# A change to a kernel

A Trainium2 kernel in raw Bass. Each change is traced through the code before it is run; then its result is given, and at the end why.

## The kernel

This version passes the check below. Parts that the changes do not touch are left out, as marked.

~~~python
from contextlib import ExitStack
import numpy as np
import concourse.bass as bass
from concourse import mybir
P = 128
B, T, D = 8, 256, 1024
KT = D // P
H, G, HD = 32, 8, 32
HG = H // G
NKV = G * HD
NQKV = D + 2 * NKV
R = 16
LORA_SCALE = 2.0
E = 4
ER = E * R
EC = ER + E
FFN_SCALE = 4.0
T2 = 2 * T
PAIRS = B // 2
# ... lines 20 to 49 left out
    def at(name, shape, dt, offset):
        return nc.alloc_sbuf_tensor_at(name, shape, dt, offset=offset)
    return at
def fold_stage(nc, sem, at, ctx, wq, v_hi, v_lo, id_sb, idx_sb, ones, W, Wqkv, bias, lora_BT, ident, idx, idx2_sb, idx2,
               b_scratch, bb_scratch):
    st = Stage()
# ... lines 56 to 80 left out
    st.w_used, st.tile_done, st.id_landed, st.idx_landed = w_used, tile_done, id_landed, idx_landed
    st.b_used, st.bias_done, st.bp_stored, st.brow_stored = b_used, bias_done, bp_stored, brow_stored
    st.tile_lo, st.bp_done, st.brow_done, st.ones_set = tile_lo, bp_done, brow_done, ones_set
# ... lines 84 to 87 left out
    def sync(sp, ahead):
# ... lines 89 to 99 left out
        for j in range(CHUNKS):
# ... lines 101 to 105 left out
            else:
                ahead(sp)
# ... lines 108 to 120 left out
    def scalar(act, ahead):
# ... lines 122 to 130 left out
        for j in range(CHUNKS):
            if j == CHUNKS - 1:
                ahead(act, False)
# ... lines 134 to 145 left out
            else:
                ahead(act, True)
# ... lines 148 to 156 left out
    def vector(dve, ahead):
# ... lines 158 to 184 left out
        for j in range(CHUNKS):
            accumulate(j)
            if j == CHUNKS - 1:
                ahead(dve, False)
# ... lines 189 to 202 left out
            else:
                ahead(dve, True)
# ... lines 205 to 267 left out
    st.sync, st.gpsimd, st.scalar, st.vector, st.tensor = sync, gpsimd, scalar, vector, tensor
    return st
# ... lines 270 to 296 left out
STEPS = 2 * G
N = PAIRS * STEPS
LAST = N - STEPS
def work(n, part):
    if n >= N:
        return
    for w in WORK[n % STEPS][part]:
# ... lines 304 to 306 left out
        if p < PAIRS:
# ... lines 308 to 318 left out
def attend_stage(nc, sem, at, ctx, wq, v_hi, v_lo, id_sb, idx_sb, ones, nmax, nmax_parts, before, ahead, xT, lora_A, b_scratch,
# ... lines 320 to 323 left out
    st = Stage()
    x = at("x_hl", [P, KT, 2, T2], F32R, R0)
    x_raw = at("x_raw", [P, KT, 2, T2], F32, R0)
    p_sum = at("p_sum", [P, HG * T], F32, R1)
    u_stack = at("u_stack", [98, T2], F32R, R1 + 10240)
    b_stack = at("b_stack", [98, NQKV], F32R, R1 + 12288)
    a_raw = at("a_raw", [P, 2, KT, R], F32, R1 + 18432)
    u_tok = at("u_tok", [P, TILES, 2, R], F32, R1 + 19456)
    k_stack = at("k_stack", [98, 2, G, T], F32R, R2)
    q_stack = at("q_stack", [98, QS, 2, HG, T], F32R, R2 + 16384)
    probs = at("probs", [P, KK, HG * T], F32, R2 + 40960)
    v_sb = [at("v_sb0", [P, 2, KK, G, HD], F32, R1 + 6144), at("v_sb1", [P, 2, KK, G, HD], F32, R2 + 49152)]
    nmax_rows = at("nmax_rows", [16, 2, P], F32, R2 + 53248)
    o_sb = [at("o_sb0", [P, 2, T], F32, R1 + 4096), at("o_sb1", [P, 2, T], F32, R2 + 54272)]
    den_sb, rden_sb = at("den_sb", [P, P], F32, R2 + 56320), at("rden_sb", [P, P], F32, R2 + 56832)
    psP = ctx.enter_context(nc.psum_tensor("psP", [P, 2, 512], F32))
    psS = ctx.enter_context(nc.psum_tensor("psS", [P, 2, 512], F32))
    psT = ctx.enter_context(nc.psum_tensor("psT", [P, 2, 512], F32))
    psO = ctx.enter_context(nc.psum_tensor("psO", [P, 2, T], F32))
    psM = ctx.enter_context(nc.psum_tensor("psM", [P, 512], F32))
    x_landed = [sem(f"x_landed{k}") for k in range(KT)]
    x_hi_done, x_lo_done, x_used = sem("x_hi_done"), sem("x_lo_done"), sem("x_used")
    x_lo_pool = sem("x_lo_pool")
    a_landed, a_hi_done, a_lo_done = sem("a_landed"), sem("a_hi_done"), sem("a_lo_done")
    filled, b_landed = sem("filled"), sem("b_landed")
    proj_done, proj_act, proj_dve = sem("proj_done"), sem("proj_act"), sem("proj_dve")
    r_added = sem("r_added")
    half_hi = sem("half_hi")
    k_dup = [sem(f"k_dup{j}") for j in range(2)]
    q_dup = [sem(f"q_dup{j}") for j in range(QS)]
    q_first = sem("q_first")
    s_done, s_max = sem("s_done"), sem("s_max")
    nmax_hi, nmax_lo = sem("nmax_hi"), sem("nmax_lo")
    turned, rows_done = sem("turned"), sem("rows_done")
    rows_landed = [sem(f"rows_landed{i}") for i in range(2)]
    st_done, exp_done = sem("st_done"), sem("exp_done")
    sum_done, pv_done, o_copied = sem("sum_done"), sem("pv_done"), sem("o_copied")
    den_landed, rden_done, rden_stored = sem("den_landed"), sem("rden_done"), sem("rden_stored")
# ... lines 362 to 367 stand in the diff
    def where(n):
        s = n % STEPS
        return n // STEPS, s // 2, s % 2, (n // 2) % QS
    def bank(p, u):
        return unit(p, u) % 2
    def factor(c, low):
        i = (NKV + V0 + low * R) if c == 0 else (1 - low) * R
        return slice(i, i + R)
    def pair_rows(scratch, p):
        return scratch[2 * p:2 * p + 2].rearrange("b h g t -> (b h g t)").rearrange("(p i) -> p i", i=P)
    def load_den(sp, p):
        for i in range(2):
            sp.wait_ge(o_stored[i], 32 * G * (p + 1))
        sp.dma_start(den_sb[:], pair_rows(den_scratch, p)).then_inc(den_landed, 16)
    def invert(dve, p):
        dve.wait_ge(den_landed, 16 * (p + 1))
        if p:
            dve.wait_ge(rden_stored, 16 * p)
        dve.reciprocal(rden_sb[:], den_sb[:]).then_inc(rden_done, 1)
    def store_rden(sp, p):
        sp.wait_ge(rden_done, p + 1)
        sp.dma_start(pair_rows(rden_scratch, p), rden_sb[:]).then_inc(rden_stored, 16)
    def load_x(sp, p, k):
        if p:
            sp.wait_ge(x_used, KT * (p - 1) + k + 1)
        elif k < KT - 1:
            sp.wait_ge(before.w_used, k + 1)
        else:
            sp.wait_ge(before.tile_done, CHUNKS * KT)
        sp.dma_start(both(x_raw[:, k, 1]), xT[2 * p:2 * p + 2, :, k].rearrange("b p t -> p b t")).then_inc(x_landed[k], 16)
    def split_x_hi(act, p, k):
        act.wait_ge(x_landed[k], 16 * (p + 1))
        nc.scalar.activation(x[:, k, 0], x_raw[:, k, 1], ACT.Copy).then_inc(x_hi_done, 1)
    def split_x_lo(engine, p, k, done):
        engine.wait_ge(x_hi_done, KT * p + k + 1)
        engine.tensor_tensor(x[:, k, 1], x_raw[:, k, 1], f(x[:, k, 0]), ALU.subtract).then_inc(done, 1)
    def x_split(pe, p, k):
        by_pool = list(X_LO_POOL.values())
# ... lines 406 to 437 left out
    def sync(sp):
# ... lines 439 to 454 left out
        def step(n):
            p, s = n // STEPS, n % STEPS
            more = n < N and p + 1 < PAIRS
            if 1 <= n <= N:
# ... lines 459 to 466 left out
            ahead.sync(sp, n, 0)
# ... lines 468 to 475 left out
            if p and n < N and s == 5:
                load_den(sp, p - 1)
            if p and n < N and s == 7:
                store_rden(sp, p - 1)
# ... lines 480 to 483 left out
                double(*unit_)
            if more and s == 13:
                load_b(p + 1)
            ahead.sync(sp, n, 1)
        sp.wait_ge(before.bp_stored, 32 * CHUNKS)
        sp.wait_ge(before.brow_stored, 16 * CHUNKS)
        load_b(0)
        double(0, "k0")
        for half in range(2):
            if half == 0:
                sp.wait_ge(half_hi, SEQ_QK.index("q0") + 1)
            else:
                sp.wait_ge(proj_act, read_unit(0, "q0") + 1)
            sp.dma_start(f(q_stack[64:96, 0, :, 2 * half:2 * half + 2]), f(q_stack[0:32, 0, :, 2 * half:2 * half + 2])
                         ).then_inc(q_dup[0] if half else q_first, 16)
        double(0, "q1")
        for n in range(N + 3):
            step(n)
    def gpsimd(pool):
        def load_a(p):
            for c in range(2):
                slot = pool.value_load(idx_sb[0:1, 2 * p + c:2 * p + c + 1], min_val=0, max_val=31)
                pool.dma_start(a_raw[:, c], lora_A[bass.ds(slot, 1)].rearrange("s p k r -> p (s k) r")
                               ).then_inc(a_landed, 16)
        pool.wait_ge(before.w_used, 6)
        load_a(0)
        pool.memset(u_tok[:], 0.0).then_inc(filled, 1)
        pool.wait_ge(filled, 1)
        pool.memset(f(u_stack[96:98]), -1.0).then_inc(filled, 1)
        pool.wait_ge(filled, 2)
        pool.wait_ge(before.bias_done, CHUNKS)
        pool.memset(f(k_stack[96:98]), 1.0).then_inc(filled, 1)
        for n in range(N):
            p, s = n // STEPS, n % STEPS
            if s == 1 and p + 1 < PAIRS:
                pool.wait_ge(a_lo_done, p + 1)
                load_a(p + 1)
            for hp in range(2):
# ... lines 522 to 529 stand in the diff
                split_x_lo(pool, p + 1, X_LO_POOL[s + 2], x_lo_pool)
            ahead.gpsimd(pool, n + 2)
    def scalar(act):
        def copy_t(p):
            act.wait_ge(proj_done, unit(p, "t") + 1)
            nc.scalar.activation(u_stack[0:32], psP[0:32, bank(p, "t")], ACT.Copy, scale=LORA_SCALE)
            nc.scalar.activation(u_stack[32:64], psP[0:32, bank(p, "t")], ACT.Copy, scale=LORA_SCALE).then_inc(proj_act, 1)
        def copy_heads(p, u, to):
            act.wait_ge(proj_done, unit(p, u) + 1)
            for h in range(HG):
                ins = nc.scalar.activation(to(h), both(psP[32 * h:32 * h + 32, bank(p, u)]), ACT.Copy)
                if h == 1:
                    ins.then_inc(half_hi, 1)
            ins.then_inc(proj_act, 1)
        def copy_k(p, j):
            if p:
                act.wait_ge(st_done, TILES * (STEPS * (p - 1) + 8 * (j + 1)))
            copy_heads(p, f"k{j}", lambda i: k_stack[0:32, :, 4 * j + i])
        def copy_q(p, g):
            slot, read_by = (G * p + g) % QS, 2 * (G * p + g - QS) + 1
            if read_by >= 0:
                act.wait_ge(st_done, TILES * (read_by + 1))
            copy_heads(p, f"q{g}", lambda h: q_stack[0:32, slot, :, h])
        def copy_v(p, t):
            c = t // 2
            act.wait_ge(proj_dve, read_unit(p, f"v{t}") + 1)
            if p >= 2:
                act.wait_ge(pv_done, STEPS * (p - 1))
            nc.scalar.activation(v_sb[p % 2][:, c, t % 2],
                                 psP[:, bank(p, f"v{t}"), c * V0:c * V0 + NKV].rearrange("p (g d) -> p g d", g=G),
                                 ACT.Copy).then_inc(proj_act, 1)
        def evacuate(p, u):
            if u == "t":
                copy_t(p)
            elif u[0] != "r":
                {"k": copy_k, "q": copy_q, "v": copy_v}[u[0]](p, int(u[1]))
        def exp(n, i):
            act.wait_ge(st_done, TILES * n + i + 1)
# ... lines 568 to 576 left out
        def step(n):
            p, s = n // STEPS, n % STEPS
            more = n < N and p + 1 < PAIRS
# ... lines 580 to 582 left out
            if 1 <= n <= N:
                act.wait_ge(turned, n)
                nc.scalar.activation(nmax_rows[:, (n - 1) % 2], psM[0:16, 0:P], ACT.Copy).then_inc(rows_done, 1)
            if 2 <= n <= N + 1:
# ... lines 587 to 598 left out
            if 2 <= n <= N + 1:
# ... lines 600 to 608 left out
            ahead.scalar(act, n)
# ... lines 610 to 612 left out
        for n in range(N + 3):
            step(n)
    def vector(dve):
        def lows(p, u, to, hi):
            for h in range(HG):
# ... lines 618 to 646 left out
        def maxima(n, i):
            hp, qt = i // 2, i % 2
            dve.wait_ge(s_done, TILES * n + i + 1)
            dve.tensor_reduce(nmax[:, n % 2, 2 * hp:2 * hp + 2, qt], psS[:, i % 2].rearrange("p (h k) -> p h k", h=2),
# ... lines 651 to 658 left out
        def step(n):
            p, s = n // STEPS, n % STEPS
            more = n < N and p + 1 < PAIRS
            if n < N:
# ... lines 663 to 672 left out
            ahead.vector(dve, n, 0)
            if n < N:
# ... lines 675 to 679 left out
            if p and n < N and s == 6:
                invert(dve, p - 1)
# ... lines 682 to 691 left out
            ahead.vector(dve, n, 1)
# ... lines 693 to 695 left out
        for n in range(N + 3):
            step(n)
    def tensor(pe):
        def free(p, u):
# ... lines 700 to 707 left out
            else:
                pe.wait_ge(before.tile_lo, CHUNKS * KT)
# ... lines 710 to 720 left out
        def project(p, u, first, end):
# ... lines 722 to 725 left out
            for k in range(first, end):
                for n_, (w, part) in enumerate(((0, 0), (0, 1), (1, 0))):
                    mm = pe.matmul(out, wq[:, i, w, k * P:(k + 1) * P], x[:, k, part],
                                   start=(k == 0 and n_ == 0), stop=False)
# ... lines 730 to 755 left out
        def low_rank_v(p, c):
            free(p, f"r{c}")
            for t in range(2):
                toks = slice(c * T + t * P, c * T + (t + 1) * P)
# ... lines 760 to 762 left out
        def run_work(n, part):
            for p, u, first, end in work(n, part):
                start_unit(p, u, first, end)
            ahead.tensor(pe, n, part)
# ... lines 767 to 775 left out
        def scores(n, i):
            p, g, c, slot = where(n)
            hp, qt = i // 2, i % 2
# ... lines 779 to 792 left out
            for j in range(2):
                mm = pe.matmul(psS[:, i % 2, j * T:(j + 1) * T], q_stack[0:96, slot, c, 2 * hp + j, qt * P:(qt + 1) * P],
                               k_stack[0:96, c, g], start=True, stop=True)
            mm.then_inc(s_done, 1)
        def scores_t(n, i):
            p, g, c, slot = where(n)
            hp, kt = i // 2, i % 2
# ... lines 800 to 803 left out
            pe.matmul(psT[:, kt], k_stack[0:98, c, g, kt * P:(kt + 1) * P],
                      q_stack[0:98, slot, c, 2 * hp:2 * hp + 2].rearrange("p h t -> p (h t)"),
                      start=True, stop=True).then_inc(st_done, 1)
        def outputs(n):
# ... lines 808 to 813 left out
            for kt in range(KK):
                for h in range(HG):
                    pe.matmul(psO[HD * h:HD * h + HD, 0], v_sb[p % 2][:, c, kt, g], probs[:, kt, h * T:(h + 1) * T],
                              start=(kt == 0), stop=(kt == KK - 1))
            pe.wait_ge(sum_done, 2 * (n + 1))
            for h in range(HG):
                mm = pe.matmul(psO[HD * h:HD * h + HD, 1], ones[:], p_sum[:, h * T:(h + 1) * T], start=True, stop=True)
# ... lines 821 to 826 left out
        def step(n):
            if n < N:
# ... lines 829 to 831 left out
            if n >= 3:
                outputs(n - 3)
            if 1 <= n <= N:
                turn(n - 1)
            if 2 <= n <= N + 1:
                scores_t(n - 2, 0)
                scores_t(n - 2, 1)
            if n < N:
                scores(n, 2)
                scores(n, 3)
            run_work(n, 1)
            if 2 <= n <= N + 1:
                scores_t(n - 2, 2)
                scores_t(n - 2, 3)
        for u in ("v0", "v1", "v2", "v3", "t", "k0", "q0", "q1"):
            start_unit(0, u, 0, KT)
        for n in range(N + 3):
            step(n)
    st.ahead_sync, st.ahead_scalar, st.ahead_vector = ahead_sync, ahead_scalar, ahead_vector
    st.sync, st.gpsimd, st.scalar, st.vector, st.tensor = sync, gpsimd, scalar, vector, tensor
    st.load_den, st.invert, st.store_rden = load_den, invert, store_rden
    return st
def finish_stage(nc, sem, at, ctx, wq, id_sb, idx_sb, before, ahead, xT, oT, rden_scratch, Wo, cond2, RA, ffn_B, outT):
    RAW, SPLIT = 4, 2
    YT = KT // 2
    ROWS = 2 * KT
    CH = 6
    LASTP = PAIRS - 1
    ROWS_HI = {14: [0], 15: [1], 16: [2, 3], 17: [4], 18: [5]}
    ROWS_LO = {(15, 0): [0], (15, 1): [1], (16, 1): [2, 3], (17, 1): [4], (18, 1): [5]}
    ROWS_MULT = {(16, 0): 0, (16, 1): 1, (17, 1): 2, (18, 0): 3, (18, 1): 4}
    ROWS_LOAD = {13: range(4), 16: range(4, 6)}
    WO_LOAD = {1: [0], 2: [1], 3: [2], 4: [3], 5: [4], 6: [5], 7: [6], 8: [7]}
    WO_FREE = ["q1", "q1", "q1", "q2", "q3", "k1", "q4", "q5"]
    WO_SPLIT = {3 + k: k for k in range(KT)}
    FIRST_TILES = {place: m for m, place in enumerate([(12, 0), (12, 1), (13, 0), (13, 1), (14, 0), (14, 1), (15, 0)])}
    st = Stage()
    wo_raw = at("wo_raw", [P, KT, 2, D], F32, WQ)
# ... lines 870 to 875 stand in the diff
    x_even = at("x_even", [P, YT, 2, 2, T], F32, R0 + 6400)
    x_odd = [at(f"x_odd{j}", [P, 2, 2, T], F32, offset)
             for j, offset in enumerate((R0 + 30976, R0 + 35072, R2 + 52736, R2 + 35584))]
    cond_at = [R1 + 6400, R1 + 10496, R1 + 14592, E0]
    cond_raw = [at(f"cond_raw{i}", [P, D], F32, offset) for i, offset in enumerate(cond_at)]
    cond_lo = [at(f"cond_lo{i}", [P, D], F32R, offset) for i, offset in enumerate(cond_at)]
    cond_hi = at("cond_hi", [P, SPLIT, D], F32R, R0 + 22784)
    y_sb = [at(f"y_sb{j}", [P, 2, T], F32, offset) for j, offset in enumerate(cond_at)]
    g_sb = at("g_sb", [EC, D], F32, R2 + 31488)
    fb_raw = at("fb_raw", [P, D], F32, R2 + 35584)
    fb_stack = at("fb_stack", [P, D], F32R, R2 + 39680)
    g_t = [at(f"g_t{c}", [P, KT, EC], F32, R2 + 43776 + 2176 * c) for c in range(2)]
    gated = [at(f"gated{c}", [P, 2, P], F32, R2 + 43776 + 2176 * c) for c in range(2)]
    mid = [at(f"mid{c}", [P, 2, EC], F32, R2 + 44800 + 2176 * c) for c in range(2)]
    gated_hi, gated_lo = at("gated_hi", [P, 2, T], F32R, R2 + 48128), at("gated_lo", [P, 2, T], F32R, R2 + 50176)
    shift, gate, losses = (at(name, [P, 2, E], F32, R2 + 52224 + 32 * i) for i, name in enumerate(("shift", "gate", "losses")))
    top, gsum = (at(name, [P, 2], F32, R2 + 52320 + 32 * i) for i, name in enumerate(("top", "gsum")))
    beats = at("beats", [P, 2, E, E], F32, R2 + 52384)
    psW = ctx.enter_context(nc.psum_tensor("psW", [P, 2, 512], F32))
    psG = ctx.enter_context(nc.psum_tensor("psG", [P, 2, 512], F32))
    psY = ctx.enter_context(nc.psum_tensor("psY", [P, 2, 512], F32))
    psX = ctx.enter_context(nc.psum_tensor("psX", [P, 2, 512], F32))
    wo_landed = [sem(f"wo_landed{i}") for i in range(KT)]
    wo_hi_done, wo_lo_done = sem("wo_hi_done"), sem("wo_lo_done")
    const_landed, fb_landed = sem("const_landed"), sem("fb_landed")
    o_landed = [sem(f"o_landed_{c}") for c in range(2)]
    x_landed = [sem(f"x2_landed{m}") for m in range(KT)]
    o_normal, o_hi_done, o_lo_done = sem("o_normal"), sem("o_hi_done"), sem("o_lo_done")
    wo_done, x2_done = sem("wo_done"), sem("x2_done")
    cond_landed = [sem(f"cond_landed{i}") for i in range(RAW)]
    cond_hi_done, cond_lo_done, cond_used = sem("cond_hi_done"), sem("cond_lo_done"), sem("cond_used")
    ra_hi_done, ra_lo_done = sem("ra_hi_done"), sem("ra_lo_done")
    fb_hi_done, fb_lo_done = sem("fb_hi_done"), sem("fb_lo_done")
    g_copied = sem("g_copied")
    gt_done, gt_copied = sem("gt_done"), sem("gt_copied")
    mid_done = sem("mid_done")
    chain = sem("chain")
    shifted, gate_exp = sem("shifted"), sem("gate_exp")
    gated_done, gated_turned = sem("gated_done"), sem("gated_turned")
    gated_hi_done, gated_lo_done = sem("gated_hi_done"), sem("gated_lo_done")
    y_done, y_added = sem("y_done"), sem("y_added")
    z_done, z_copied, z_added = sem("z_done"), sem("z_copied"), sem("z_added")
    stored = sem("stored")
    def tile(p, m):
        return KT * (p + 1) + m
    HALF = tile(LASTP, KT - 1)
    TILES_OF = [KT * (n + 1) if n < 2 else tile(n // 2 + 1, 0) for n in range(B - 2)] + [HALF + 1, HALF + 2]
    def two(ap):
        return ap.rearrange("p c t -> p (c t)")
    def x_two(p, j):
        return x_odd[j][:] if p % 2 else x_even[:, j]
    def x_tile(p, m):
        return x_two(p, m // 2)[:, m % 2]
    def o_part(n, part):
        if n < 2:
# ... lines 931 to 947 stand in the diff
        s = n - LAST
        if part == 0:
            if s == -2:
                sp.wait_ge(before.proj_done, unit(PAIRS - 1, "v3") + 1)
# ... lines 952 to 957 stand in the diff
            sp.dma_start(wo_raw[:, k, 1], Wo[k * P:(k + 1) * P]).then_inc(wo_landed[k], 16)
        if s == 11:
            sp.wait_ge(before.x_used, KT * (PAIRS - 1) + 6)
            for m in range(4):
                load_x(sp, 0, m)
        if s == 12:
            sp.wait_ge(before.proj_done, PAIRS * NS)
            sp.dma_start(ra_raw[:], RA).then_inc(const_landed, 16)
            for m in range(4, KT):
# ... lines 967 to 972 stand in the diff
                sp.wait_ge(y_added, KT * p + m + 1)
                sp.dma_start(outT[2 * p:2 * p + 2, :, m].rearrange("b p t -> p b t"), x_tile(p, m)).then_inc(stored, 16)
        def store_two(n, j):
# ... lines 976 to 991 stand in the diff
                    load_o(sp, n)
            store(p - 1)
            if p < LASTP:
                sp.wait_ge(stored, 16 * KT * p)
                for m in range(KT):
                    load_x(sp, p + 1, m)
        for n, j in ((B - 2, 0), (B - 2, 1), (B - 2, 2), (B - 1, 0), (B - 2, 3), (B - 1, 1), (B - 1, 2), (B - 1, 3)):
            if n == B - 2:
                sp.wait_ge(z_added, j + 1)
            else:
                sp.wait_ge(y_added, KT * LASTP + j + 1)
            store_two(n, j)
        sp.wait_ge(stored, 16 * (KT * LASTP + 2 * YT))
    def load_cond(pool, n, ks):
        slot = pool.value_load(idx_sb[0:1, n:n + 1], min_val=0, max_val=7)
        for k in ks:
            if KT * n + k >= RAW:
                pool.wait_ge(cond_used, KT * n + k - RAW + 1)
            pool.dma_start(cond_raw[k % RAW][:], cond2[bass.ds(slot, 1), k].rearrange("s p d -> (s p) d")
# ... lines 1011 to 1017 stand in the diff
            x = x_two(LASTP, j)[:, :, 0]
            pool.tensor_tensor(x, x, y_sb[j][:], ALU.add).then_inc(z_added, 1)
    def normalise(dve, n, ks=slice(0, KT), done=True):
        dve.wait_ge(o_landed[n % 2], 16 * (HG + 1) * (n // 2 + 1))
        ins = dve.tensor_tensor(o_land(n)[:, ks], o_land(n)[:, ks], rden_land(n)[:, ks], ALU.mult)
        if done:
            ins.then_inc(o_normal, 1)
    def scale_hi(act, n):
        act.wait_ge(o_normal, n + 1)
        nc.scalar.activation(o_part(n, 0), o_land(n), ACT.Copy).then_inc(o_hi_done, 1)
    def scale_lo(dve, n, ks=slice(0, KT), done=True):
        dve.wait_ge(o_hi_done, n + 1)
        ins = dve.tensor_tensor(o_part(n, 1)[:, ks], o_land(n)[:, ks], f(o_part(n, 0)[:, ks]), ALU.subtract)
        if done:
            ins.then_inc(o_lo_done, 1)
    def residual(dve, i):
        if i < tile(1, 0):
            p, m = 0, i % KT
            x, w = x_tile(p, m)[:, i // KT], psW[:, i % 2, 0:T]
        elif i < HALF:
            p, m = i // KT - 1, i % KT
            x, w = two(x_tile(p, m)), psW[:, i % 2]
        else:
            p, m = LASTP, KT - 1
            x, w = x_tile(p, m)[:, i - HALF], psW[:, i % 2, 0:T]
        if i < KT or tile(1, 0) <= i <= HALF:
            dve.wait_ge(x_landed[m], 16 * (p + 1))
        dve.wait_ge(wo_done, i + 1)
        dve.tensor_tensor(x, x, w, ALU.add).then_inc(x2_done, 1)
    def w_o_tile(pe, i, m, o, n, ks=range(KT)):
        out = psW[:, i % 2, 0:n]
        if ks[0] == 0 and i >= 2:
            pe.wait_ge(x2_done, i - 1)
        for k in ks:
            for j, (w, part) in enumerate(((0, 0), (0, 1), (1, 0))):
                mm = pe.matmul(out, wq[:, k, w, m * P:(m + 1) * P], o(part, k),
                               start=(k == 0 and j == 0), stop=(k == KT - 1 and j == 2))
        if ks[-1] == KT - 1:
            mm.then_inc(wo_done, 1)
    def one_tile(pe, n, m, ks=range(KT)):
        if n == 0 and m < 2:
            pe.wait_ge(wo_lo_done, KT)
            pe.wait_ge(o_lo_done, 1)
            pe.wait_ge(before.proj_act, PAIRS * NR - 1 + m)
            pe.wait_ge(before.proj_dve, PAIRS * NR - 1 + m)
        w_o_tile(pe, KT * n + m, m, lambda part, k: o_part(n, part)[:, k], T, ks)
    def pair_tile(pe, p, m, ks=range(KT)):
        w_o_tile(pe, tile(p, m), m, lambda part, k: two(o_split[p % 2][:, part, k]), T2, ks)
    def half_tile(pe, c, ks=range(KT)):
        w_o_tile(pe, HALF + c, KT - 1, lambda part, k: o_split[LASTP % 2][:, part, k, c], T, ks)
# ... lines 1068 to 1076 left out
    def cond_row(pe, r):
        n, k = r // KT, r % KT
        pe.wait_ge(cond_lo_done, r + 1)
        if k == 0:
            if n == 0:
                pe.wait_ge(ra_lo_done, 1)
                pe.wait_ge(before.s_max, 4 * N)
            else:
                pe.wait_ge(g_copied, n)
        for i, (a, w) in enumerate(((ra_hi, cond_hi[:, r % SPLIT]), (ra_hi, cond_lo[r % RAW]),
                                    (ra_lo, cond_hi[:, r % SPLIT]))):
            for half in range(2):
                mm = pe.matmul(psG[0:EC, half], a[:, k], w[:, half * 512:(half + 1) * 512],
                               start=(k == 0 and i == 0), stop=(k == KT - 1 and i == 2))
        mm.then_inc(cond_used, 1)
    def ahead_scalar(act, n):
        s = n - LAST
        if s in WO_SPLIT:
            k = WO_SPLIT[s]
            act.wait_ge(wo_landed[k], 16)
            nc.scalar.activation(wq[:, k, 0], wo_raw[:, k, 1], ACT.Copy).then_inc(wo_hi_done, 1)
        if s == 2:
            scale_hi(act, 0)
        if s == 13:
            act.wait_ge(const_landed, 16)
            nc.scalar.activation(ra_hi[:], ra_raw[:], ACT.Copy).then_inc(ra_hi_done, 1)
        for r in ROWS_HI.get(s, ()):
            cond_row_hi(act, r)
        if s == 15:
            scale_hi(act, 1)
    def ahead_vector(dve, n, part):
        s = n - LAST
        if part == 1 and s in (1, 2):
            normalise(dve, 0, slice(KT // 2 * (s - 1), KT // 2 * s), s == 2)
        if part == 1 and s in (3, 4):
            scale_lo(dve, 0, slice(KT // 2 * (s - 3), KT // 2 * (s - 2)), s == 4)
        m = FIRST_TILES.get((s, 0) if part else (s - 1, 1))
        if m is not None:
            residual(dve, m)
        if part == 1 and s == 13:
            dve.wait_ge(ra_hi_done, 1)
            dve.tensor_tensor(ra_lo[:], ra_raw[:], f(ra_hi[:]), ALU.subtract).then_inc(ra_lo_done, 1)
        if part == 1 and s == 14:
            normalise(dve, 1)
        if part == 1 and s == 17:
            residual(dve, KT - 1)
        for r in ROWS_LO.get((s, part), ()):
            cond_row_lo(dve, r)
        if part == 0 and s == 16:
            scale_lo(dve, 1)
    def ahead_gpsimd(pool, n):
        s = n - LAST
        if s in WO_SPLIT:
            k = WO_SPLIT[s]
            pool.wait_ge(wo_hi_done, k + 1)
            pool.tensor_tensor(wq[:, k, 1], wo_raw[:, k, 1], f(wq[:, k, 0]), ALU.subtract).then_inc(wo_lo_done, 1)
        if s == 13:
# ... lines 1134 to 1141 stand in the diff
            one_tile(pe, 0, m)
        if (n - LAST, part) in ((16, 0), (17, 0)):
            one_tile(pe, 0, KT - 1, range(4) if n - LAST == 16 else range(4, KT))
        if (n - LAST, part) == (18, 1):
            pe.wait_ge(o_lo_done, 2)
            one_tile(pe, 1, 0, range(4))
        r = ROWS_MULT.get((n - LAST, part))
        if r is not None:
            cond_row(pe, r)
    def turned_at(n):
        return psY if n % 2 else psX
    def scalar(act):
        def gates(n):
            act.wait_ge(shifted, n + 1)
            nc.scalar.activation(gate[:], shift[:], ACT.Exp).then_inc(gate_exp, 1)
        def gated_part(n):
            act.wait_ge(gated_turned, n + 1)
            nc.scalar.activation(gated_hi[:, n % 2], psX[:, n % 2, 0:T], ACT.Copy, scale=FFN_SCALE).then_inc(gated_hi_done, 1)
        def copy_g(n):
            act.wait_ge(cond_used, KT * (n + 1))
            nc.scalar.activation(g_sb[:], psG[0:EC].rearrange("p a b -> p (a b)"), ACT.Copy).then_inc(g_copied, 1)
        def turn_copies(n):
            for half in range(2):
                act.wait_ge(gt_done, 2 * n + half + 1)
                nc.scalar.activation(g_t[n % 2][:, 4 * half:4 * half + 4],
                                     turned_at(n)[:, half, 0:4 * EC].rearrange("p (k e) -> p k e", k=4),
                                     ACT.Copy).then_inc(gt_copied, 1)
        def first():
            cond_row_hi(act, 6)
            cond_row_hi(act, 7)
            act.wait_ge(fb_landed, 32)
            nc.scalar.activation(fb_stack[:], fb_raw[:], ACT.Copy).then_inc(fb_hi_done, 1)
            copy_g(0)
            cond_row_hi(act, KT)
            turn_copies(0)
            cond_row_hi(act, KT + 1)
        def second():
            gates(0)
# ... lines 1180 to 1214 left out
        act.wait_ge(before.pv_done, N)
        act.wait_ge(before.o_copied, N)
        first()
        second()
        for p in range(1, PAIRS):
# ... lines 1220 to 1233 left out
    def vector(dve):
        def gates(n):
            done = [0]
            middle = psX[:, n % 2, 0:2 * EC].rearrange("p (t e) -> p t e", t=2)
            logit = mid[n % 2][:, :, ER:EC]
# ... lines 1239 to 1241 left out
                dve.wait_ge(chain, CH * n + done[0] + 1)
            dve.wait_ge(mid_done, n + 1)
            dve.tensor_reduce(top[:], middle[:, :, ER:EC], AX.X, ALU.max)
            step(dve.tensor_copy(mid[n % 2][:], middle))
            dve.tensor_tensor(shift[:], logit, top[:].unsqueeze(2).to_broadcast([P, 2, E]), ALU.subtract).then_inc(shifted, 1)
            for i in range(E):
                if i:
                    ins = dve.tensor_tensor(beats[:, :, i, 0:i], logit[:, :, 0:i], logit[:, :, i:i + 1].to_broadcast([P, 2, i]),
                                            ALU.is_lt)
                if i < E - 1:
                    ins = dve.tensor_tensor(beats[:, :, i, i + 1:E], logit[:, :, i:i + 1].to_broadcast([P, 2, E - 1 - i]),
                                            logit[:, :, i + 1:E], ALU.is_ge)
            step(ins)
            step(dve.tensor_reduce(losses[:], beats[:].rearrange("p t i j -> p t j i"), AX.X, ALU.add))
            dve.wait_ge(gate_exp, n + 1)
            step(dve.scalar_tensor_tensor(gate[:], losses[:], 1.5, gate[:], ALU.is_lt, ALU.mult))
            step(dve.tensor_reduce(gsum[:], gate[:], AX.X, ALU.add))
            step(dve.reciprocal(gsum[:], gsum[:]))
            assert done[0] == CH
            for t in range(2):
                for copy in range(2):
                    ins = dve.scalar_tensor_tensor(gated[n % 2][:, t, copy * ER:(copy + 1) * ER].rearrange("p (e r) -> p e r", e=E),
                                                   mid[n % 2][:, t, 0:ER].rearrange("p (e r) -> p e r", e=E), gsum[:, t:t + 1],
                                                   gate[:, t].unsqueeze(2).to_broadcast([P, E, R]), ALU.mult, ALU.mult)
            ins.then_inc(gated_done, 1)
        def gated_part(n):
            dve.wait_ge(gated_hi_done, n + 1)
            dve.scalar_tensor_tensor(gated_lo[:, n % 2], psX[:, n % 2, 0:T], FFN_SCALE, f(gated_hi[:, n % 2]),
                                     ALU.mult, ALU.subtract).then_inc(gated_lo_done, 1)
        def add_y(p, m):
            dve.wait_ge(y_done, KT * p + m + 1)
            x = two(x_tile(p, m))
            dve.tensor_tensor(x, x, psY[:, m % 2], ALU.add).then_inc(y_added, 1)
        def add_last(j):
            dve.wait_ge(y_done, KT * LASTP + j + 1)
            x = x_two(LASTP, j)[:, :, 1]
            dve.tensor_tensor(x, x, last_bank(j).rearrange("p (m t) -> p m t", m=2), ALU.add).then_inc(y_added, 1)
        def first():
            cond_row_lo(dve, 6)
# ... lines 1281 to 1287 stand in the diff
            cond_row_lo(dve, KT + 1)
        def second():
            residual(dve, KT + 1)
            gates(0)
            for m in range(KT):
                if m > 1:
                    residual(dve, KT + m)
                if m < 6:
# ... lines 1296 to 1301 stand in the diff
                cond_row_lo(dve, ROWS + r)
            gates(1)
        def pair(p):
            a, b = 2 * p, 2 * p + 1
            for m in range(KT - 1):
                residual(dve, tile(p, m))
                if m < 2:
                    gated_part(a - 2 + m)
                for r in range(2 * m + 2, 2 * m + 4):
                    cond_row_lo(dve, ROWS * p + r)
                if 2 <= m < 6:
                    add_y(p - 1, 2 * m - 4)
                    add_y(p - 1, 2 * m - 3)
                if p < LASTP and m in (1, 2):
                    normalise(dve, a + m + 1)
                if p < LASTP and m in (5, 6):
                    scale_lo(dve, a + m - 3)
            residual(dve, tile(p, KT - 1))
            if p < LASTP:
                for r in range(2):
                    cond_row_lo(dve, ROWS * (p + 1) + r)
                gates(a)
                gates(b)
        first()
        second()
        for p in range(1, PAIRS):
            pair(p)
        gates(B - 2)
        residual(dve, HALF + 1)
        gated_part(B - 2)
        gates(B - 1)
        gated_part(B - 1)
        for j in range(YT):
            add_last(j)
    def tensor(pe):
        def turn_g(n):
            if n == 0:
                pe.wait_ge(before.o_copied, N)
# ... lines 1340 to 1342 left out
            for half in range(2):
                for k in range(4):
                    kk = 4 * half + k
                    mm = pe.transpose(turned_at(n)[:, half, k * EC:(k + 1) * EC], g_sb[:, kk * P:(kk + 1) * P],
# ... lines 1347 to 1374 left out
        def y_two(n, j, out, done):
            for m in (2 * j, 2 * j + 1):
                for i, g in enumerate((gated_hi, gated_lo)):
                    if m == 0:
                        pe.wait_ge(gated_lo_done if i else gated_hi_done, n + 1)
                    mm = pe.matmul(out[:, m % 2 * T:(m % 2 + 1) * T], fb_stack[:, m * P:(m + 1) * P], g[:, n % 2],
# ... lines 1381 to 1402 left out
        def pair(p):
            a, b = 2 * p, 2 * p + 1
            pe.wait_ge(o_lo_done, b + 1)
# ... lines 1406 to 1408 left out
                    turn_g(a)
                    pair_tile(pe, p, m, range(4, KT))
                else:
                    pair_tile(pe, p, m)
                cond_row(pe, ROWS * p + 2 * m)
                cond_row(pe, ROWS * p + 2 * m + 1)
                if m < 2:
                    turn_gated(a - 2 + m)
                elif m < 6:
                    y_tile(p - 1, 2 * m - 4)
                    y_tile(p - 1, 2 * m - 3)
            if p < LASTP:
                pair_tile(pe, p, KT - 1, range(4))
                cond_row(pe, ROWS * p + 14)
                cond_row(pe, ROWS * p + 15)
                pair_tile(pe, p, KT - 1, range(4, KT))
                turn_g(b)
                middle(a)
                middle(b)
        first()
        second()
        for p in range(1, PAIRS):
            pair(p)
        half_tile(pe, 0)
        cond_row(pe, ROWS * LASTP + 14)
        cond_row(pe, ROWS * LASTP + 15)
        middle(B - 2)
        half_tile(pe, 1, range(4))
        turn_g(B - 1)
        half_tile(pe, 1, range(4, KT))
        middle(B - 1, range(1))
        turn_gated(B - 2)
        middle(B - 1, range(1, 2))
        for j in range(YT):
            y_two(B - 2, j, z_bank(j), z_done)
        turn_gated(B - 1)
        for j in range(YT):
            if j >= 2:
# ... lines 1447 to 1453 stand in the diff
def build(nc, a, outT):
    oT = nc.dram_tensor("o_scratch", (B, P, G, T), F32).ap()
    den_scratch = nc.dram_tensor("den_scratch", (B, HG, G, T), F32).ap()
    rden_scratch = nc.dram_tensor("rden_scratch", (B, HG, G, T), F32).ap()
    b_scratch = nc.dram_tensor("b_scratch", (2, P, NQKV), F32).ap()
    bb_scratch = nc.dram_tensor("bb_scratch", (2, NQKV), F32).ap()
    with ExitStack() as outer:
        def sem(name):
            return outer.enter_context(nc.semaphore(name))
        at = placer(nc)
        wq = at("wq", [P, NB, 2, D], F32R, WQ)
        v_hi, v_lo = at("v_hi", [P, KT, VC], F32R, VW), at("v_lo", [P, KT, NKV], F32R, VW + KT * VC * 4)
        id_sb = at("id_sb", [P, P], F32, SMALL)
        idx_a, idx_c = at("idx_a", [1, B], I32, SMALL + 512), at("idx_c", [1, B], I32, SMALL + 544)
        ones = at("ones", [P, HD], F32, SMALL + 608)
        nmax = at("nmax", [P, 2, HG, 2], F32, SMALL + 736)
        nmax_parts = at("nmax_parts", [P, 2, 2 * HG * 2], F32R, SMALL + 800)
        ahead = Stage()
        with ExitStack() as ctx:
            fold = fold_stage(nc, sem, at, ctx, wq, v_hi, v_lo, id_sb, idx_a, ones, a["W"], a["Wqkv"], a["bias"], a["lora_BT"],
                              a["ident"], a["itok_A"], idx_c, a["itok_C"], b_scratch, bb_scratch)
        with ExitStack() as ctx:
            attend = attend_stage(nc, sem, at, ctx, wq, v_hi, v_lo, id_sb, idx_a, ones, nmax, nmax_parts, fold, ahead, a["xT"],
                                  a["lora_A"], b_scratch, bb_scratch, oT, den_scratch, rden_scratch)
        with ExitStack() as ctx:
            finish = finish_stage(nc, sem, at, ctx, wq, id_sb, idx_c, attend, ahead, a["xT"], oT, rden_scratch, a["Wo"], a["cond2"],
                                  a["RA"], a["ffn_B"], outT)
        with nc.Block() as block:
            @block.sync
            def _(sp):
                fold.sync(sp, attend.ahead_sync)
                attend.sync(sp)
                finish.sync(sp)
            @block.gpsimd
            def _(pool):
                fold.gpsimd(pool)
                attend.gpsimd(pool)
                finish.gpsimd(pool)
# ... lines 1492 to 1506 left out
def kernel(x, itok_B_0_23, itok_B_3_7, L0_cond_W, L0_cond_b, L0_cond_lora_As, L0_cond_lora_Bs, L0_attn_w_q,
# ... lines 1508 to 1515 left out
    arrays = {
# ... lines 1517 to 1520 left out
        "bias": np.asarray(L0_cond_b).reshape(KT, P).T,
# ... lines 1522 to 1526 left out
        "RA": tiles(np.concatenate([np.asarray(L0_ffn_A).reshape(ER, D), np.asarray(L0_ffn_router_w)], axis=0).T),
        "ffn_B": np.swapaxes(np.asarray(L0_ffn_B), 1, 2).reshape(ER, D),
# ... lines 1529 to 1536 left out
    outT = nc.dram_tensor("outT", (B, P, KT, T), F32, kind="ExternalOutput").ap()
# ... lines 1538 to 1540 left out
    return np.ascontiguousarray(out.transpose(0, 3, 2, 1).reshape(B, T, D))
~~~

## The check

Each version is built for the chip and then run in the instruction-level simulator with its race detector on. The run must end, and the outputs must be finite and agree with the reference within bounds. A version can fail by a data race, a semaphore race, a deadlock, NaN or inf, wrong values, a read of memory that it has not written, or a refusal by the build. The simulator fills memory that was never written with NaN and refuses most reads of bytes that still belong to an earlier tile.

## Change 1, to the kernel above

~~~diff
--- before.py
+++ after.py
@@ -362,6 +362,7 @@
     o_stored = [sem(f"o_stored{i}") for i in range(2)]
     st.proj_done, st.proj_act, st.proj_dve, st.s_max = proj_done, proj_act, proj_dve, s_max
     st.exp_done, st.pv_done, st.o_copied, st.o_stored = exp_done, pv_done, o_copied, o_stored
+    st.st_done = st_done
     st.rden_stored, st.x_used = rden_stored, x_used
     def both(ap):
         return ap.rearrange("p (b t) -> p b t", b=2)
@@ -522,8 +523,6 @@
                 pool.wait_ge(exp_done, TILES * n + 2 * hp + 2)
                 if n and hp == 0:
                     pool.wait_ge(pv_done, n)
-                if n == N - 1 and hp == 1:
-                    ahead.gpsimd_last(pool)
                 heads = slice(hp * T2, (hp + 1) * T2)
                 pool.tensor_tensor(p_sum[:, heads], probs[:, 0, heads], probs[:, 1, heads], ALU.add).then_inc(sum_done, 1)
             if p + 1 < PAIRS and s + 2 in X_LO_POOL:
@@ -870,6 +869,7 @@
     O_EVEN, O_ODD = WQ + KT * 2 * D * 4, R1 + 18688
     o_raw = at("o_raw", [P, 2, 2, KT, T], F32, O_EVEN)
     o_pair = [at(f"o_pair{i}", [P, 2, KT, 2, T], F32, offset) for i, offset in enumerate((O_EVEN, O_ODD))]
+    o_second = at("o_second", [P, KT, 2, T], F32, O_EVEN + KT * 2 * T * 4)
     o_split = [at(f"o_split{i}", [P, 2, KT, 2, T], F32R, offset) for i, offset in enumerate((O_EVEN, O_ODD))]
     ra_raw = at("ra_raw", [P, KT, EC], F32, R0 + 28672)
     ra_hi, ra_lo = at("ra_hi", [P, KT, EC], F32R, E0 + 4096), at("ra_lo", [P, KT, EC], F32R, E0 + 6272)
@@ -931,17 +931,25 @@
             return wq[:, VB - 2 * n + part].rearrange("p w (k t) -> p (w k) t", t=T)
         return o_split[n // 2 % 2][:, part, :, n % 2]
     def o_land(n):
-        return o_raw[:, 1 - n, 1] if n < 2 else o_pair[n // 2 % 2][:, 1, :, n % 2]
+        if n < 2:
+            return o_raw[:, 1 - n, 1]
+        return o_second[:, :, n % 2] if n < 4 else o_pair[n // 2 % 2][:, 1, :, n % 2]
     def rden_land(n):
         return o_raw[:, 1 - n, 0] if n < 2 else o_pair[n // 2 % 2][:, 0, :, n % 2]
-    def load_o(sp, n):
-        if n >= 4:
-            sp.wait_ge(wo_done, tile(n // 2 - 1, 0))
+    def load_rden(sp, n):
         sp.wait_ge(before.rden_stored, 16 * (n // 2 + 1))
         for h in range(HG):
             sp.dma_start(rden_land(n)[HD * h:HD * h + HD], rden_scratch[n, h:h + 1].to_broadcast([HD, G, T])
                          ).then_inc(o_landed[n % 2], 16)
+    def load_values(sp, n):
         sp.dma_start(o_land(n), oT[n]).then_inc(o_landed[n % 2], 16)
+    def load_o(sp, n):
+        if n >= 4:
+            sp.wait_ge(wo_done, tile(n // 2 - 1, 0))
+        if n == 4:
+            sp.wait_ge(o_lo_done, 4)
+        load_rden(sp, n)
+        load_values(sp, n)
     def load_x(sp, p, m):
         sp.dma_start(x_tile(p, m), xT[2 * p:2 * p + 2, :, m].rearrange("b p t -> p b t")).then_inc(x_landed[m], 16)
     def ahead_sync(sp, n, part):
@@ -952,6 +960,10 @@
                 for i in range(2):
                     sp.wait_ge(before.o_stored[i], 32 * G)
                 load_o(sp, 0)
+            if s == 18:
+                sp.wait_ge(before.st_done, 4 * N)
+                for n_ in (2, 3):
+                    load_rden(sp, n_)
             return
         for k in WO_LOAD.get(s, ()):
             sp.wait_ge(before.proj_done, unit(PAIRS - 1, WO_FREE[k]) + 1)
@@ -967,6 +979,14 @@
                 load_x(sp, 0, m)
         if s == 13:
             load_o(sp, 1)
+        if s == 14:
+            sp.wait_ge(before.st_done, 4 * (LAST + 12))
+            for half in range(2):
+                sp.dma_start(fb_raw[ER * half:ER * (half + 1)], ffn_B).then_inc(fb_landed, 16)
+        if s == 17:
+            sp.wait_ge(wo_done, KT)
+            for n_ in (2, 3):
+                load_values(sp, n_)
     def sync(sp):
         def store(p):
             for m in range(KT):
@@ -976,16 +996,14 @@
             sp.dma_start(outT[n, :, 2 * j:2 * j + 2], x_two(LASTP, j)[:, :, n % 2]).then_inc(stored, 16)
         sp.wait_ge(before.pv_done, N)
         sp.wait_ge(before.o_copied, N)
-        for half in range(2):
-            sp.dma_start(fb_raw[ER * half:ER * (half + 1)], ffn_B).then_inc(fb_landed, 16)
         before.load_den(sp, PAIRS - 1)
-        load_o(sp, 2)
-        before.store_rden(sp, PAIRS - 1)
-        load_o(sp, 3)
+        for c in range(2):
+            sp.wait_ge(o_landed[c], 16 * (HG + 1) * 2)
         for m in range(KT):
             if m == 6:
                 sp.wait_ge(fb_lo_done, 1)
             load_x(sp, 1, m)
+        before.store_rden(sp, PAIRS - 1)
         for p in range(1, PAIRS):
             if p < LASTP:
                 for n in (2 * p + 2, 2 * p + 3):
@@ -1011,7 +1029,7 @@
                            ).then_inc(cond_landed[k % RAW], 16)
     def gpsimd(pool):
         for n in range(B):
-            load_cond(pool, n, range(7, KT) if n == 0 else range(KT))
+            load_cond(pool, n, range(6, KT) if n == 0 else range(KT))
         pool.wait_ge(gated_done, B)
         for j in range(YT):
             pool.wait_ge(z_copied, j + 1)
@@ -1134,8 +1152,6 @@
             pool.wait_ge(before.proj_done, PAIRS * NS)
         if s in ROWS_LOAD:
             load_cond(pool, 0, ROWS_LOAD[s])
-    def ahead_gpsimd_last(pool):
-        load_cond(pool, 0, [6])
     def ahead_tensor(pe, n, part):
         m = FIRST_TILES.get((n - LAST, part))
         if m is not None:
@@ -1281,7 +1297,6 @@
             dve.memset(beats[:], 0.0).then_inc(chain, 1)
             residual(dve, KT)
             cond_row_lo(dve, 7)
-            before.invert(dve, PAIRS - 1)
             dve.wait_ge(fb_hi_done, 1)
             dve.tensor_tensor(fb_stack[ER:P], fb_raw[ER:P], f(fb_stack[ER:P]), ALU.subtract).then_inc(fb_lo_done, 1)
             cond_row_lo(dve, KT)
@@ -1296,6 +1311,8 @@
                     cond_row_lo(dve, KT + m + 2)
                 if m in (2, 3):
                     normalise(dve, m)
+                if m == 4:
+                    before.invert(dve, PAIRS - 1)
                 if m in (5, 6):
                     scale_lo(dve, m - 3)
             for r in range(2):
@@ -1447,7 +1464,7 @@
                 pe.wait_ge(z_copied, j - 1)
             y_two(B - 1, j, last_bank(j), y_done)
     ahead.sync, ahead.gpsimd, ahead.scalar, ahead.vector = ahead_sync, ahead_gpsimd, ahead_scalar, ahead_vector
-    ahead.tensor, ahead.gpsimd_last = ahead_tensor, ahead_gpsimd_last
+    ahead.tensor = ahead_tensor
     st.sync, st.gpsimd, st.scalar, st.vector, st.tensor = sync, gpsimd, scalar, vector, tensor
     return st
 _INS = ["xT", "itok_A", "itok_C", "W", "bias", "lora_A", "lora_BT", "Wqkv", "Wo", "cond2", "RA", "ffn_B", "ident"]
~~~

### Trace

**Step 1. The hunks in order.**
- `st.st_done = st_done` exports a semaphore.
- Pool's `ahead.gpsimd_last` call is removed from the last attention step.
- `o_second` is new: [P, 8, 2, 256] F32, 16384 bytes at `O_EVEN + 16384`.
- `o_land` for n = 2, 3 moves to `o_second`. `load_o` splits into `load_rden` and `load_values`, with an `o_lo_done` wait at n = 4.
- `ahead_sync` gains `load_rden(2)` and `load_rden(3)` at s = 18 part 0, `fb_raw` loads at s = 14, and `load_values(2)` and `load_values(3)` at s = 17.
- In `finish.sync`, the `fb_raw` loads and `load_o(2)`, `load_o(3)` go; two `o_landed` waits come in; `store_rden(PAIRS - 1)` moves behind the `load_x(sp, 1, m)` loop.
- Pool's `load_cond` for n = 0 starts at row 6, and `ahead_gpsimd_last` goes.
- DVE's `before.invert(dve, PAIRS - 1)` moves from `first()` to `second()` at m = 4.

**Step 2. Constants.** STEPS = 16, N = 64, LAST = 48. `o_pair` is 2·8·2·256·4 = 32768 bytes, so `o_pair[1]` spans R1+18688 to R1+51456. The definitions of R1, R2, QS and VB are in left-out lines. Overlaps within one region can still be computed exactly.

**Step 3. `o_second`: may the values land while older data is in use?** `o_raw[1]` (n = 0) fills O_EVEN+16384 to +32768, the same bytes as `o_second`. Its readers are `normalise(0)`, `scale_hi(0)` and `scale_lo(0)`, at s = 1 to 4. The `o_part(0, ·)` operands are in `wq` blocks and are read by `one_tile(pe, 0, m)`. The new loads sit behind `sp.wait_ge(wo_done, KT)`, that is 8. Tile 7 completes at PE (17, 0), after tiles 0 to 6, and tile 0 waited for `o_lo_done` 1. If the `o_part(0)` blocks coincide with these bytes, the wait also covers them. For n = 4, the same bytes are rewritten only after `sp.wait_ge(o_lo_done, 4)`, so the last `scale_lo(3)` read is finished.

**Step 4. Can the early increments of `o_landed[1]` satisfy the wait for n = 1?** `normalise(1)` waits for 80 at DVE s = 14 part 1. `load_values(3)` needs `wo_done` 8. Tile 7 waits for `x2_done` ≥ 6, so `residual(5)`, which DVE executes at s = 15 part 0, must have completed. That follows the wait for 80 in DVE's FIFO. The new increments are therefore ordered after it. The wait of `normalise(2)` is 16·5·2 = 160, matching four rden DMAs and one values DMA per n, twice.

**Step 5. rden landing for n = 2, 3.** `o_pair[1][:, 0]` lies at R1+18688 to R1+35072, and depending on R2 it may reach into `k_stack`. `sp.wait_ge(before.st_done, 4 * N)` at s = 18 means every `scores_t` is complete; PE matmuls complete in program order, so every `scores` is too. `rden_stored` 32 was reached in pair 2. `scale_lo(2)` now writes the second half of `o_split[1]` without a prior DMA there; it follows `o_hi_done`, `o_normal` and `o_landed`, hence the same `st_done` wait. There is no cycle: PE passes the last `scores_t` in step 65, and SP asks in step 66.

**Step 6. `fb_raw` at s = 14.** Bytes R2+35584 to R2+39680. `q_stack` starts at R2+16384 with 8192 bytes per slot, and `probs` at R2+40960 fits QS = 3. The bytes are then in slot 2. Pair 3's groups are 24 to 31; the last with remainder 2 is 29, n = 58 and 59. `st_done` ≥ 4·(48+12) = 240 means n ≤ 59 is finished. That threshold is exact. PE reaches it in step 61 without needing SP's step 62, so no stall arises.

**Step 7. Pool rows.** Row 6 now follows the attention loop and waits `cond_used` ≥ 6−4+1 = 3, the same threshold as before. The three-row requirement is met by `ROWS_MULT` at (16,0), (16,1), (17,2's absence) and so on.

**Step 8. Correction to step 7.** The `ROWS_MULT` entries are (16,0), (16,1), (17,1), (18,0), (18,1) for rows 0 to 4. `cond_used` 3 therefore comes at PE (17,1). It does not depend on row 6, so Pool is not held forever.

**Step 9. The moved `store_rden`: which waits moved with it?** `store_rden(sp, 3)` begins with `sp.wait_ge(rden_done, p + 1)`, the proof that `dve.reciprocal(rden_sb[:], den_sb[:])` has finished. It used to stand before the `load_x(sp, 1, m)` loop, and now stands behind it. Does that loop write anything that `invert` uses?

`den_sb` is [P, 128] F32 at R2+56320, so it occupies R2+56320 to R2+56832. `rden_sb` starts at R2+56832.

`x_tile(1, m)` is `x_odd[m // 2][:, m % 2]`. `x_odd[2]` is [P, 2, 2, 256] F32, 4096 bytes at R2+52736, ending at R2+56832. For m = 4 the DMA writes R2+52736 to R2+54784. For m = 5 it writes R2+54784 to R2+56832. The last 512 bytes of the m = 5 write are exactly `den_sb`.

**Step 10. Does another line order them?** The SP sequence is now `before.load_den(sp, PAIRS - 1)`, which writes `den_sb`; waits for `o_landed[0]` and `o_landed[1]` at 160; `load_x` for m = 0 to 5; `fb_lo_done` at m = 6; `load_x` for m = 6, 7; then `store_rden`.
- The `o_landed` waits concern loads of n = 2, 3. They say nothing of `den_landed` or `rden_done`.
- The finish-stage `load_x` contains no wait.
- `fb_lo_done` comes after m = 5 is issued, and belongs to DVE's `first()`, before `invert` anyway.

On DVE, `invert` is now in `second()` at m = 4, after `gates(0)` and residuals 9 to 12. It waits for `den_landed` 64 and `rden_stored` 48; neither holds off the load of m = 5.

So the m = 5 write of `den_sb` is unordered with the reciprocal's read. It is also unordered with the write of `load_den`: the Trainium skill's DMA page states that two DMAs through the same engine or queue are not ordered, and only the completion semaphore orders them. SP never waits for `den_landed`.

**Step 11. The remaining moves.** `store_rden(3)` waits for `rden_done` 4, which needs only `invert` in `second()`. No printed DVE wait before m = 4 depends on an SP action after `store_rden`. The rden loads for n = 6, 7 wait for `rden_stored` 64, after it in SP order. A hang does not appear.

**Step 12. Weighing.** The waits at s = 14, 17 and 18 and the `o_lo_done` wait hold. The unguarded overlap between `x_odd[2]` and `den_sb` exists on every schedule, since no semaphore path joins the m = 5 load to the reciprocal. In the likely timing `den_sb` also holds x when it is inverted, which would spoil pair 3's softmax normalisation, but that effect is met later than the conflicting accesses. The forecast is a data race on R2+56320 to R2+56832.

Verdict before the run: it fails with a data race (chance of passing: 3 in 100).

### Result

The version failed with a data race.

~~~text
RaceCondition: Single-core race (core 0)
WRITE(x_odd2_102) without proper synchronization with prior op WRITE(den_sb_87) that updates den_landed to 64, but this WRITE only waited on den_landed >= 48. Both are SDMA packets (numbered per (queue, engine) ring, over the whole run, in the order their producers registered them): prior is packets on HWDGE queue of SP (qSPDynamicHW) engines 0,1,2,3,4,5,6,7,8,9,10,11,12,13,14,15 (#435 on engine 0); current is packets on HWDGE queue of SP (qSPDynamicHW) engines 0,1,2,3,4,5,6,7,8,9,10,11,12,13,14,15 (#441 on engine 0): same ring (engine 0), but no packet from #435 up to (not including) #441 car [cut]
Prior Instruction I-835 :  SP DMACopy wait:S[o_stored1]>=1024 out=[dt.float32@den_sb_87_set:[[128, 128], [1, 128]]] in=[dt.float32@den_scratch_set+49152:[[128, 128], [1, 128]]] queue=qSPDynamicHW mode=Copy oob_is_err=True cce_op=AluOpType.bypass single_packet=False ant_dge_precooked=True  update:S[den_landed]+=16
Current Instruction I-843 :  SP DMACopy out=[dt.float32@x_odd2_102_set+512:[[1024, 128], [256, 2], [1, 256]]] in=[dt.float32@in_xT_set+525568:[[2048, 128], [262144, 2], [1, 256]]] queue=qSPDynamicHW mode=Copy oob_is_err=True cce_op=AluOpType.bypass single_packet=False ant_dge_precooked=True  update:S[x2_landed5]+=16
~~~

## Trying a fix

Steps 9 and 10 found this fault. The current I-843 is the m = 5 load into `x_odd2_102`, signalling `x2_landed5`; the prior I-835 is `load_den` into `den_sb_87`, bringing `den_landed` to 64, while only 48 was ordered. The message is cut after the ring packets #435 and #441.

~~~diff
--- before.py
+++ after.py
@@ -1001,8 +1001,9 @@
             sp.wait_ge(o_landed[c], 16 * (HG + 1) * 2)
         for m in range(KT):
+            if m == 5:
+                before.store_rden(sp, PAIRS - 1)
             if m == 6:
                 sp.wait_ge(fb_lo_done, 1)
             load_x(sp, 1, m)
-        before.store_rden(sp, PAIRS - 1)
         for p in range(1, PAIRS):
             if p < LASTP:
~~~

`store_rden` now waits for `rden_done` 4 before the m = 5 load, and the reciprocal behind it waited for `den_landed` 64, so both the write and the read of `den_sb` are ordered. Loads 0 to 4 end below R2+56320 or lie elsewhere. The new risk is a hang: loads 5 to 7 now wait for `invert` in `second()`, but their first printed readers are in `pair(1)`, after it. A hidden race in the moved o or rden loads remains possible but unlikely. Chance of passing: 86 in 100.

The patched version passed the check.

The run confirms that loads 0 to 4 may precede `store_rden` and that holding load 5 for `rden_done` 4 brings no hang; the patched version was not run on a chip. The patch cures the fault. It gives up the overlap of loads 5 to 7 with the wait for `invert`; loads 6 and 7 need no such order, but follow on SP. The forecast's hang argument rests on printed readers alone, and its place for loads 0 to 3 rests on `R0`, whose value is in left-out lines.

## Why change 1 failed

The rule comes from the code's offsets and the Trainium skill's DMA page: a DMA that overwrites bytes that an earlier DMA wrote must be ordered after that write, for example by that DMA's completion semaphore, through its own engine's wait or through another engine that waited for it, because sharing a queue does not order their writes.

Before the change, `before.store_rden(sp, PAIRS - 1)` stood ahead of the `load_x` loop, and its wait on the reciprocal protected `den_sb`. A chip can be harmed too: nothing keeps x out of `den_sb` until the reciprocal has read it.

The trace in hindsight. Steps 9 and 10 decided it: the wait lost with the moved `store_rden`, then 52736 + 4096 = 56832 against `den_sb` at 56320. Step 12 put the reciprocal's read first, while the message names the write-write pair that step 10 also gave.

Step 7's "(17,2's absence)" names no `ROWS_MULT` key, and step 8 gives the right one, row 2 at (17,1). Step 3 left the place of the `o_part(0)` blocks conditional, since `VB` is not printed.

The pass supports the early `fb_raw`, rden and value loads of steps 3 to 6 and the absence of a hang in step 8. Step 11 argued for `store_rden` behind the whole loop. In the patched version it stands before load 5, with `invert` left at m = 4, and that order ran to the end. No second fault showed.

To carry over. When a store is moved past other instructions of its engine, list the waits inside it and compare the byte ranges of every access that now precedes them with the buffers those waits protected.
